# A change to a kernel

A Trainium2 kernel in Tile for eight cores. Each change is traced through the code before it is run; then its result is given, and at the end why.

## The inputs

From the reference program:

~~~python
kernel_name = 'mk_prb_d1_jaxref_r8_c1e1c4'
~~~

The reference program's inputs, by name, type and shape, before any split over the cores:

~~~text
L0_attn_x: bfloat16 [4, 512, 128]
L0_attn_Wq: bfloat16 [128, 128]
L0_attn_Wk: bfloat16 [128, 128]
L0_attn_Wv: bfloat16 [128, 128]
L0_attn_Wo: bfloat16 [128, 128]
L0_attn_W_down_kv: bfloat16 [128, 32]
L0_attn_W_up_k: bfloat16 [32, 128]
L0_attn_W_up_v: bfloat16 [32, 128]
L0_ffn_Wr: bfloat16 [8, 128]
L0_ffn_br: bfloat16 [8]
L0_ffn_W1: bfloat16 [8, 512, 128]
L0_ffn_b1: bfloat16 [8, 512]
L0_ffn_W2: bfloat16 [8, 128, 512]
L0_ffn_b2: bfloat16 [8, 128]
L0_ffn_ln_w: bfloat16 [128]
L0_ffn_ln_b: bfloat16 [128]
~~~

## The kernel

This version passes the check below.

~~~python
import numpy as np
import ml_dtypes
import concourse.bass as bass
import concourse.tile as tile
from concourse import mybir
from concourse.libnrt import PhysicalAddress
from concourse.replica_groups import get_dma_mask_from_physical
from concourse.libnrt import logical_to_physical_core_id
F32 = mybir.dt.float32
BF16 = mybir.dt.bfloat16
ALU = mybir.AluOpType
ACTF = mybir.ActivationFunctionType
C_DECAY = 0.01 * 0.01
NH = 16
E = 8
def input_shard_spec():
    return {"L0_attn_x": (("core_a", "core_b"), None, None)}
def _tables():
    u = np.arange(256)
    c = C_DECAY
    pos = np.exp(c * u)
    neg = np.exp(-c * u)
    rows = np.concatenate([pos, neg])[None, :].astype(np.float32)
    scale = 1.0 / (np.sqrt(np.float32(128.0)) + 1e-8)
    p = np.arange(128)
    cst = np.zeros((128, 260), np.float32)
    for t in (0, 1):
        v = 128 * t + p
        f = pos if t == 0 else neg
        d = np.exp(-c * np.abs(v[:, None] - v[None, :]))
        cst[:, 128 * t:128 * t + 128] = d / (f[v][:, None] * f[v][None, :])
    for q in range(128):
        cst[q, 256 + (q % 32) // 8] = scale
    return rows, cst
def kernel(tc, ins, outs):
    nc = tc.nc
    out = outs[0]
    rows_np, cst_np = _tables()
    rows_d = nc.inline_tensor(rows_np)
    cst_d = nc.inline_tensor(cst_np)
    id_d = nc.inline_tensor(np.eye(128).astype(ml_dtypes.bfloat16))
    ET = mybir.EngineType
    with (
        tc.sbuf_pool(name="c", bufs=1) as cp,
        tc.sbuf_pool(name="w", bufs=2) as wp,
        tc.psum_pool(name="big", bufs=3) as pbig,
        tc.psum_pool(name="sm", bufs=2) as psm,
        tc.manual_schedule(engines={ET.PE, ET.DVE, ET.Activation, ET.Pool, ET.SP}),
    ):
        def S(shape, dt, name):
            return cp.tile(shape, dt, name=name)
        def PF(name):
            return psm.tile([128, 512], F32, name=name, tag="sm")
        def PB(name):
            return psm.tile([128, 512], BF16, name=name, tag="sm")
        V, A, G, T, Y = nc.vector, nc.scalar, nc.gpsimd, nc.tensor, nc.sync
        x_bf = S([128, 4, 128], BF16, "x_bf")
        dec = S([128, 512], F32, "dec")
        ident = S([128, 128], BF16, "ident")
        cst = S([128, 260], F32, "cst")
        diag = cst[:, 0:256]
        mask4 = cst[:, 256:260]
        wr = S([8, 128], BF16, "wr")
        W1T = [S([128, 1, 2048], BF16, "W1Ta"), S([128, 1, 2048], BF16, "W1Tb")]
        W2T = [S([128, 4, 512], BF16, "W2Ta"), S([128, 4, 512], BF16, "W2Tb")]
        b1 = S([128, 128], BF16, "b1")
        wqkv = S([128, 4, 128], BF16, "wqkv")
        wd = S([128, 32], BF16, "wd")
        wu = S([32, 256], BF16, "wu")
        br = S([128, 8], BF16, "br")
        lnw = S([128, 128], BF16, "lnw")
        lnb = S([128, 128], BF16, "lnb")
        b2 = S([128, 128], BF16, "b2")
        zb = S([128, 512], BF16, "zb")
        ones = S([128, 128], BF16, "ones")
        mhalf = S([128, 4], F32, "mhalf")
        eps = S([128, 1], F32, "eps")
        junk = S([128, 1], F32, "junk")
        vA = S([128, 4, NH, 9], BF16, "vA")
        gat = [S([128, 8, 128], BF16, "gat0"), S([128, 8, 128], BF16, "gat1")]
        w1v = ins["L0_ffn_W1"].rearrange("e f h -> (e f) h")
        w2v = ins["L0_ffn_W2"].rearrange("e h f -> (e h) f")
        def row(nm, n):
            return ins[nm].rearrange("(o e) -> o e", o=1).to_broadcast([128, n])
        V.memset(eps[:], 1e-5)
        V.memset(zb[:], 0.0)
        V.memset(b2[:], 0.0)
        Y.dma_start(out=x_bf[:], in_=ins["L0_attn_x"][0].rearrange("(a p) d -> p a d", p=128))
        Y.dma_start(out=W1T[0][:], in_=w1v[0:2048, :], transpose=True)
        A.dma_start(out=ident[:], in_=id_d[:, :])
        A.activation(junk[:], eps[:], ACTF.Sqrt)
        b1v = ins["L0_ffn_b1"].rearrange("e (c f) -> (e c) f", f=128)
        for g in range(2, 4):
            A.dma_start(out=b1[32 * g:32 * g + 32, :], in_=b1v)
        A.dma_start(out=wqkv[:, 1, :], in_=ins["L0_attn_Wk"][:, :])
        A.dma_start(out=wqkv[:, 2, :], in_=ins["L0_attn_Wv"][:, :])
        for g in range(2):
            G.dma_start(out=b1[32 * g:32 * g + 32, :], in_=b1v)
        G.dma_start(out=wr[:], in_=ins["L0_ffn_Wr"][:, :])
        G.dma_start(out=wd[:], in_=ins["L0_attn_W_down_kv"][:, :])
        G.dma_start(out=wu[:, 0:128], in_=ins["L0_attn_W_up_k"][:, :])
        G.dma_start(out=wu[:, 128:256], in_=ins["L0_attn_W_up_v"][:, :])
        G.memset(ones[:], 1.0)
        G.memset(mhalf[:], -0.5)
        G.dma_start(out=br[:], in_=row("L0_ffn_br", 8))
        G.dma_start(out=cst[:], in_=cst_d[:, :])
        G.memset(vA[:], 1.0)
        hv = V.snap(V.partition_id() % 2)
        Y.dma_start(out=dec[:], in_=rows_d[0:1, :].to_broadcast([128, 512]))
        Y.dma_start(out=W1T[1][:], in_=w1v[2048:4096, :], transpose=True)
        Y.dma_start(out=W2T[0][:], in_=w2v[0:512, :], transpose=True)
        Y.dma_start(out=W2T[1][:], in_=w2v[512:1024, :], transpose=True)
        def own(hr, t):
            return x_bf[:, bass.ds(hr * 2 + t, 1), :]
        def oth(hr, t):
            return x_bf[:, bass.ds((1 - hr) * 2 + t, 1), :]
        wps = pbig.tile([128, 1024], F32, name="wps", tag="big")
        for i in range(9):
            T.matmul(wps[:, 0:512], zb[:, 0:128], zb[:], start=True, stop=True)
        ht = T.snap(T.partition_id() % 2)
        st = S([128, 4, 6], F32, "st")
        mv = S([128, 4, 2], F32, "mv")
        ve = S([128, 4], F32, "ve")
        rstd = S([128, 4], F32, "rstd")
        xn = S([128, 4, 128], BF16, "xn")
        xnT = S([128, 512], BF16, "xnT")
        for t in range(2):
            V.bn_stats(st[:, t:t + 1, :], own(hv, t))
        for t in range(2):
            V.bn_aggr(mv[:, t, :], st[:, t, :])
        A.activation(ve[:, 0:2], mv[:, 0:2, 1], ACTF.Sqrt, bias=eps[:])
        A.dma_start(out=wqkv[:, 0, :], in_=ins["L0_attn_Wq"][:, :])
        V.reciprocal(rstd[:, 0:2], ve[:, 0:2])
        for t in range(2):
            V.tensor_scalar(xn[:, t:t + 1, :], own(hv, t), mv[:, t, 0:1], rstd[:, t:t + 1], ALU.subtract, ALU.mult)
        gT = S([128, E, 4, 256], BF16, "gT")
        hps = {}
        def up_tile(e):
            hps[e] = pbig.tile([128, 4, 256], F32, name="hp", tag="big")
        def up_bias(e, first):
            for k in range(2):
                for m in range(2):
                    g = 32 * (2 * k + m)
                    r = g + (e + k) * 4 + 2 * m
                    st_ = first or k == 1
                    T.matmul(hps[e + k][:, 2 * m:2 * m + 2, :], b1[g:g + 32, :], ident[g:g + 32, r:r + 2].unsqueeze(2).to_broadcast([32, 2, 256]), start=st_, stop=not st_)
        def up_mm(e, first):
            for c in range(4):
                f0 = (e % 4) * 512 + c * 128
                T.matmul(hps[e][:, c, :], W1T[e // 4][:, 0, f0:f0 + 128], xnT[:, 0:256], start=(first and c % 2 == 0), stop=(not first and c % 2 == 1))
        def gelu(e):
            A.activation(gT[:, e, :, :], hps[e][:], ACTF.Gelu)
        psn = PB("ps_n")
        for t in range(2):
            T.transpose(psn[:, t * 128:(t + 1) * 128], xn[:, t, :], ident[:])
        V.tensor_copy(xnT[:, 0:256], psn[:, 0:256])
        up_tile(0)
        up_tile(1)
        up_bias(0, True)
        up_mm(0, False)
        up_mm(1, False)
        gelu(0)
        gelu(1)
        for t in range(2):
            V.bn_stats(st[:, 2 + t:3 + t, :], oth(hv, t))
        for t in range(2):
            V.bn_aggr(mv[:, 2 + t, :], st[:, 2 + t, :])
        V.tensor_scalar_add(ve[:, 2:4], mv[:, 2:4, 1], 1e-5)
        G.tensor_tensor(rstd[:, 2:4], ve[:, 2:4], mhalf[:, 0:2], ALU.pow)
        G.dma_start(out=b2[0:8, :], in_=ins["L0_ffn_b2"][:, :])
        G.dma_start(out=lnb[:], in_=row("L0_ffn_ln_b", 128))
        G.dma_start(out=lnw[:], in_=row("L0_ffn_ln_w", 128))
        G.dma_start(out=wqkv[:, 3, :], in_=ins["L0_attn_Wo"][:, :])
        hg = G.snap(G.partition_id() % 2)
        wrT = S([128, 8], BF16, "wrT")
        xT = S([128, 256], BF16, "xT")
        psx = PB("ps_x")
        T.transpose(psx[:, 256:264], wr[:], ident[0:8, 0:8])
        for t in range(2):
            T.transpose(psx[:, t * 128:(t + 1) * 128], own(ht, t), ident[:])
        sT = S([128, 128], BF16, "sT")
        aT = S([32, 128], BF16, "aT")
        mkv = S([128, 256], BF16, "mkv")
        pss = PF("ps_s")
        T.matmul(pss[:, 0:128], wqkv[:, 1, :], ident[:], start=True, stop=False)
        T.matmul(pss[:, 0:128], wqkv[:, 2, :], ident[:], start=False, stop=True)
        V.tensor_copy(wrT[:], psx[:, 256:264])
        V.tensor_copy(xT[:], psx[:, 0:256])
        V.tensor_copy(sT[:], pss[:, 0:128])
        up_tile(2)
        up_mm(2, True)
        for t in range(2):
            V.tensor_scalar(xn[:, 2 + t:3 + t, :], oth(hv, t), mv[:, 2 + t, 0:1], rstd[:, 2 + t:3 + t], ALU.subtract, ALU.mult)
        Sm = S([128, 8], F32, "Sm")
        lg = S([128, 2, 8], F32, "lg")
        lt = S([128, 2, 8], F32, "lt")
        mx = S([128, 2, 8], F32, "mx")
        dd = S([128, 2], F32, "dd")
        th = S([128, 2], F32, "th")
        w2 = S([128, 2], F32, "w2")
        cw = S([128, 8, 2], F32, "cw")
        up_tile(3)
        up_bias(2, False)
        psa = PF("ps_a")
        T.matmul(psa[0:32, 0:128], wd[:], sT[:], start=True, stop=True)
        V.tensor_copy(aT[:], psa[0:32, 0:128])
        rps = PF("rps")
        T.matmul(rps[:, 0:8], ones[:], wrT[:], start=True, stop=True)
        for a in range(2):
            T.matmul(rps[:, 8 + a * 8:16 + a * 8], xT[:, a * 128:(a + 1) * 128], wrT[:], start=True, stop=True)
        V.tensor_copy(Sm[:], rps[:, 0:8])
        for a in range(2):
            V.scalar_tensor_tensor(lt[:, a, :], Sm[:], mv[:, a, 0:1], rps[:, 8 + a * 8:16 + a * 8], ALU.mult, ALU.subtract, reverse1=True)
        for a in range(2):
            V.scalar_tensor_tensor(lg[:, a, :], lt[:, a, :], rstd[:, a:a + 1], br[:], ALU.mult, ALU.add)
        gelu(2)
        up_mm(3, False)
        gelu(3)
        pst = PB("ps_t")
        for t in range(2):
            T.transpose(pst[:, t * 128:(t + 1) * 128], xn[:, 2 + t, :], ident[:])
        V.tensor_copy(xnT[:, 256:512], pst[:, 0:256])
        psm_ = PF("ps_m")
        T.matmul(psm_[:, 0:256], aT[:], wu[:], start=True, stop=True)
        V.tensor_copy(mkv[:], psm_[:, 0:256])
        up_tile(4)
        up_mm(4, True)
        for a in range(2):
            V.max(mx[:, a, :], lg[:, a, :])
        V.tensor_sub(dd[:], mx[:, :, 0], mx[:, :, 1])
        qsb = S([128, 2, 256], BF16, "qsb")
        qm = S([128, 2, 4, 256], BF16, "qm")
        qps = PF("qps")
        T.matmul(qps[:, 0:256], wqkv[:, 0, :], xnT[:, 0:256], start=True, stop=True)
        kT = S([128, 512], BF16, "kT")
        kps = PF("kps")
        T.matmul(kps[:], mkv[:, 0:128], xnT[:], start=True, stop=True)
        dself = dec[:].rearrange("p (b u) -> p b u", b=4)[:, 0::3, :]
        V.tensor_tensor(qsb[:, 0, :].rearrange("p (b u) -> p b u", b=2), qps[:, 0:256].rearrange("p (b u) -> p b u", b=2), dself, ALU.mult)
        V.tensor_tensor(qsb[:, 1, :], qps[:, 0:256], dec[:, bass.ds(hv * 256, 256)], ALU.mult)
        V.tensor_tensor(kT[:, 0:256].rearrange("p (b u) -> p b u", b=2), kps[:, 0:256].rearrange("p (b u) -> p b u", b=2), dself, ALU.mult)
        V.scalar_tensor_tensor(kT[:, 256:512], kps[:, 256:512], float(np.exp(-C_DECAY * 256.0)), dec[:, bass.ds((1 - hv) * 256, 256)], ALU.mult, ALU.mult)
        up_tile(5)
        up_bias(4, False)
        gelu(4)
        up_mm(5, False)
        gelu(5)
        up_tile(6)
        up_mm(6, True)
        for j in range(4):
            V.tensor_scalar(qm[:, :, j, :], qsb[:], mask4[:, j:j + 1], None, ALU.mult)
        vps = PF("vps")
        for t in range(4):
            T.matmul(vps[:, t * 128:(t + 1) * 128], xnT[:, t * 128:(t + 1) * 128], mkv[:, 128:256], start=True, stop=True)
        up_tile(7)
        up_bias(6, False)
        gelu(6)
        up_mm(7, False)
        A.activation(th[:], dd[:], ACTF.Tanh, scale=0.5)
        gelu(7)
        V.tensor_copy(vA[:, :, :, 0:8], vps[:].rearrange("p (t h d) -> p t h d", t=4, h=NH))
        V.tensor_scalar(w2[:], th[:], -0.5, 0.5, ALU.mult, ALU.add)
        for a in range(2):
            V.tensor_scalar(lt[:, a, :], lg[:, a, :], mx[:, a, 1:2], w2[:, a:a + 1], ALU.is_ge, ALU.mult)
            V.tensor_scalar(cw[:, :, a], lg[:, a, :], mx[:, a, 0:1], th[:, a:a + 1], ALU.is_ge, ALU.mult)
        V.tensor_add(cw[:], cw[:], lt[:].rearrange("p a e -> p e a"))
        acc = S([128, 2, 128], F32, "acc")
        xnf = S([128, 2, 128], F32, "xnf")
        xlb = S([128, 2, 128], F32, "xlb")
        for a in range(2):
            G.tensor_scalar(xnf[:, a:a + 1, :], own(hg, a), mv[:, a, 0:1], rstd[:, a:a + 1], ALU.subtract, ALU.mult)
        for a in range(2):
            G.tensor_tensor(xlb[:, a:a + 1, :], own(hg, a), lnb[:].unsqueeze(1), ALU.add)
        for a in range(2):
            G.memset(gat[a][:], 0.0)
        base = S([128, 2, 128], F32, "base")
        fin = [S([128, 128], BF16, "fin0"), S([128, 128], BF16, "fin1")]
        oT = S([128, 2, 128], BF16, "oT")
        yps, tmps = {}, {}
        def moe_down(e):
            if e % 2 == 0:
                yps[e // 2] = psm.tile([128, 4, 128], F32, name="yp", tag="sm")
            yp = yps[e // 2]
            for a in range(2):
                T.matmul(yp[:, (e % 2) * 2 + a, :], ident[:, e:e + 1].to_broadcast([128, 128]), b2[:], start=True, stop=False)
                for c in range(4):
                    T.matmul(yp[:, (e % 2) * 2 + a, :], gT[:, e, c, a * 128:(a + 1) * 128], W2T[e // 4][:, c, (e % 4) * 128:(e % 4 + 1) * 128], start=False, stop=(c == 3))
        def moe_add(k, first=False):
            tmp = wp.tile([128, 4, 128], F32, name="tmp", tag="tmp")
            V.tensor_tensor(tmp[:], yps[k][:], cw[:, 2 * k:2 * k + 2, :].rearrange("p e a -> p (e a)").unsqueeze(2).to_broadcast([128, 4, 128]), ALU.mult)
            for q in range(2):
                G.tensor_tensor(acc[:], xnf[:] if first and q == 0 else acc[:], tmp[:, 2 * q:2 * q + 2, :], ALU.add)
        st2 = S([128, 2, 6], F32, "st2")
        mv2 = S([128, 2, 2], F32, "mv2")
        ve2 = S([128, 2], F32, "ve2")
        rs2 = S([128, 2], F32, "rs2")
        def moe_stats():
            for a in range(2):
                V.bn_stats(st2[:, a, :], acc[:, a, :])
            for a in range(2):
                V.bn_aggr(mv2[:, a, :], st2[:, a, :])
            V.tensor_scalar_add(ve2[:], mv2[:, :, 1], 1e-12)
            G.tensor_tensor(rs2[:], ve2[:], mhalf[:, 0:2], ALU.pow)
        def moe_base():
            V.scalar_tensor_tensor(base[:, 0, :], acc[:, 0, :], mv2[:, 0, 0:1], lnw[:], ALU.subtract, ALU.mult)
            V.scalar_tensor_tensor(base[:, 0, :], base[:, 0, :], rs2[:, 0:1], xlb[:, 0, :], ALU.mult, ALU.add)
            G.tensor_scalar(base[:, 1, :], acc[:, 1, :], mv2[:, 1, 0:1], rs2[:, 1:2], ALU.subtract, ALU.mult)
            G.tensor_tensor(base[:, 1, :], base[:, 1, :], lnw[:], ALU.mult)
            G.tensor_tensor(base[:, 1, :], base[:, 1, :], xlb[:, 1, :], ALU.add)
        tiles = []
        for a in range(2):
            n = [(a, 2, 0), (a, 2, 1), (a, 3, 0), (a, 3, 1), (a, 1 - a, 0), (a, 1 - a, 1)]
            d = [(a, a, 0), (a, a, 1)]
            tiles += [n[0], n[1], n[2], n[3], d[0], n[4], d[1], n[5]]
        NT = len(tiles)
        sps, exs, ops = {}, {}, {}
        def scores(i):
            a, kt, gp = tiles[i]
            var = 1 if kt >= 2 else 0
            sp = pbig.tile([128, 2, 4, 128], F32, name="sp", tag="big")
            sps[i] = sp
            for gg in range(2):
                g = gp * 2 + gg
                T.matmul(sp[:, gg, :, :], kT[32 * g:32 * g + 32, kt * 128:(kt + 1) * 128], qm[32 * g:32 * g + 32, var, :, a * 128:(a + 1) * 128], start=True, stop=True)
            if kt == a:
                V.tensor_tensor(sp[:].rearrange("p g j u -> p (g j) u"), sp[:].rearrange("p g j u -> p (g j) u"), diag[:, a * 128:(a + 1) * 128].unsqueeze(1).to_broadcast([128, 8, 128]), ALU.mult)
        def expo(i):
            ex = wp.tile([128, 8, 128], BF16, name="ex", tag="ex", bufs=4)
            exs[i] = ex
            A.activation(ex[:], sps[i][:].rearrange("p g j u -> p (g j) u"), ACTF.Exp)
        def av(i):
            a, kt, gp = tiles[i]
            if i % 8 == 0:
                ops[a] = PF("op")
            for hh in range(8):
                head = gp * 8 + hh
                T.matmul(ops[a][:, head * 9:head * 9 + 9], exs[i][:, hh, :], vA[:, kt, head, :], start=(i % 8 == 0 and hh == 0), stop=(i % 8 == 7 and hh == 7))
        rcs, ons = {}, {}
        def fin1(a):
            ov = ops[a][:, 0:144].rearrange("p (h d) -> p h d", d=9)
            rc = wp.tile([128, NH, 1], F32, name="rc", tag="rc")
            V.reciprocal(rc[:], ov[:, :, 8:9])
            on = wp.tile([128, NH, 8], BF16, name="on", tag="on")
            V.tensor_tensor(on[:], ov[:, :, 0:8], rc[:].to_broadcast([128, NH, 8]), ALU.mult)
            ons[a] = on
        def fin2(a):
            ps = PB("ps_ot")
            T.transpose(ps[:, 0:128], ons[a][:].rearrange("p h d -> p (h d)"), ident[:])
            V.tensor_copy(oT[:, a, :], ps[:, 0:128])
        def fin3(a):
            ps = PF("ps_f")
            T.matmul(ps[:, 0:128], oT[:, a, :], wqkv[:, 3, :], start=True, stop=True)
            V.tensor_add(fin[a][:], ps[:, 0:128], base[:, a, :])
        outv = out.rearrange("b s d -> (b s) d").rearrange("(r a p) d -> a p r d", r=8, p=128)
        def gather(cc, a):
            recv = cc.sems[a]
            for arm in tc.SwitchCoreId([ET.Pool]):
                rank = arm.logical % 8
                dst = arm.logical - rank
                me = arm.pa.phys
                dphys = logical_to_physical_core_id(dst, arm.node_id_4)
                dpa = PhysicalAddress.from_phys(dphys, node_id=arm.node_id_4)
                mask = get_dma_mask_from_physical(me, dphys)
                cc.remote_dma(gat[a][:, rank, :], fin[a][:], remote_sem=recv, pid=dpa.pnc, routing_id=dpa.rid, dma_engine_mask=mask)
                if rank == 0:
                    tot = 0
                    for r in range(8):
                        tot += bin(get_dma_mask_from_physical(logical_to_physical_core_id(dst + r, arm.node_id_4), dphys)).count("1")
                    cc.wait_inc(recv, tot, acquire=[gat[a][:]])
            Y.dma_start(out=outv[a], in_=gat[a][:])
        def warm(a, n):
            for _ in range(n):
                T.matmul(ops[a][:, 256:512], zb[:, 0:128], zb[:, 0:256], start=False, stop=False)
        with tc.collective(replica_groups=[list(range(8))], shared_outs=[gat[0][:], gat[1][:]], sems=2) as cc:
            scores(0)
            moe_down(0)
            scores(1)
            moe_down(1)
            scores(2)
            moe_add(0, True)
            moe_down(2)
            moe_down(3)
            moe_add(1)
            expo(0)
            expo(1)
            expo(2)
            for k in range(7):
                a = k // 4
                scores(2 * k + 3)
                if k < 6:
                    scores(2 * k + 4)
                av(2 * k)
                if k < 4:
                    moe_down(4 + k)
                else:
                    warm(a, 4)
                if k == 4:
                    fin2(0)
                    moe_stats()
                if k == 5:
                    moe_base()
                    fin3(0)
                warm(a, 2)
                av(2 * k + 1)
                if k == 1:
                    moe_add(2)
                if k == 3:
                    fin1(0)
                    moe_add(3)
                if k == 6:
                    gather(cc, 0)
                expo(2 * k + 3)
                if k < 6:
                    expo(2 * k + 4)
            av(14)
            av(15)
            fin1(1)
            fin2(1)
            fin3(1)
            gather(cc, 1)
~~~

## The check

Each version is built for the chip and then run in the instruction-level simulator with its race detector on. The run must end, and the outputs must be finite and agree with the reference within bounds. A version can fail by a data race, a semaphore race, a deadlock, NaN or inf, wrong values, a read of memory that it has not written, or a refusal by the build. The simulator fills memory that was never written with NaN and refuses most reads of bytes that still belong to an earlier tile. Tile gives a tile its slot at its first write; tiles of one tag take their slots in the order in which the code first writes them, while other ready work may be reordered; a deadlock over slots is found when the kernel is built.

## Change 1, to the kernel above

~~~diff
--- before.py
+++ after.py
@@ -77,13 +77,15 @@
         eps = S([128, 1], F32, "eps")
         junk = S([128, 1], F32, "junk")
         vA = S([128, 4, NH, 9], BF16, "vA")
-        gat = [S([128, 8, 128], BF16, "gat0"), S([128, 8, 128], BF16, "gat1")]
+        gat = [nc.dram_tensor("gat%d" % a, [8, 128, 128], BF16) for a in range(2)]
         w1v = ins["L0_ffn_W1"].rearrange("e f h -> (e f) h")
         w2v = ins["L0_ffn_W2"].rearrange("e h f -> (e h) f")
         def row(nm, n):
             return ins[nm].rearrange("(o e) -> o e", o=1).to_broadcast([128, n])
         V.memset(eps[:], 1e-5)
         V.memset(zb[:], 0.0)
+        zf = S([128, 1024], BF16, "zf")
+        G.memset(zf[:], 0.0)
         V.memset(b2[:], 0.0)
         Y.dma_start(out=x_bf[:], in_=ins["L0_attn_x"][0].rearrange("(a p) d -> p a d", p=128))
         Y.dma_start(out=W1T[0][:], in_=w1v[0:2048, :], transpose=True)
@@ -115,9 +117,9 @@
         def oth(hr, t):
             return x_bf[:, bass.ds((1 - hr) * 2 + t, 1), :]
         wps = pbig.tile([128, 1024], F32, name="wps", tag="big")
-        for i in range(9):
+        ht = T.snap(T.partition_id() % 2)
+        for i in range(8):
             T.matmul(wps[:, 0:512], zb[:, 0:128], zb[:], start=True, stop=True)
-        ht = T.snap(T.partition_id() % 2)
         st = S([128, 4, 6], F32, "st")
         mv = S([128, 4, 2], F32, "mv")
         ve = S([128, 4], F32, "ve")
@@ -272,7 +274,7 @@
         for a in range(2):
             G.tensor_tensor(xlb[:, a:a + 1, :], own(hg, a), lnb[:].unsqueeze(1), ALU.add)
         for a in range(2):
-            G.memset(gat[a][:], 0.0)
+            Y.dma_start(out=gat[a].rearrange("(r k) p d -> (r p d)", k=1).rearrange("(q f) -> q f", q=128), in_=zf[:])
         base = S([128, 2, 128], F32, "base")
         fin = [S([128, 128], BF16, "fin0"), S([128, 128], BF16, "fin1")]
         oT = S([128, 2, 128], BF16, "oT")
@@ -351,7 +353,7 @@
             ps = PF("ps_f")
             T.matmul(ps[:, 0:128], oT[:, a, :], wqkv[:, 3, :], start=True, stop=True)
             V.tensor_add(fin[a][:], ps[:, 0:128], base[:, a, :])
-        outv = out.rearrange("b s d -> (b s) d").rearrange("(r a p) d -> a p r d", r=8, p=128)
+        outv = out.rearrange("b s d -> (b s d)").rearrange("(r a q) -> a r q", r=8, a=2)
         def gather(cc, a):
             recv = cc.sems[a]
             for arm in tc.SwitchCoreId([ET.Pool]):
@@ -361,17 +363,17 @@
                 dphys = logical_to_physical_core_id(dst, arm.node_id_4)
                 dpa = PhysicalAddress.from_phys(dphys, node_id=arm.node_id_4)
                 mask = get_dma_mask_from_physical(me, dphys)
-                cc.remote_dma(gat[a][:, rank, :], fin[a][:], remote_sem=recv, pid=dpa.pnc, routing_id=dpa.rid, dma_engine_mask=mask)
+                cc.remote_dma(gat[a][rank, :, :], fin[a][:], remote_sem=recv, pid=dpa.pnc, routing_id=dpa.rid, dma_engine_mask=mask)
                 if rank == 0:
                     tot = 0
                     for r in range(8):
                         tot += bin(get_dma_mask_from_physical(logical_to_physical_core_id(dst + r, arm.node_id_4), dphys)).count("1")
-                    cc.wait_inc(recv, tot, acquire=[gat[a][:]])
-            Y.dma_start(out=outv[a], in_=gat[a][:])
+                    cc.wait_inc(recv, tot, acquire=[gat[a][:, :, :]])
+            Y.dma_start(out=outv[a], in_=gat[a].rearrange("r p d -> r (p d)"))
         def warm(a, n):
             for _ in range(n):
                 T.matmul(ops[a][:, 256:512], zb[:, 0:128], zb[:, 0:256], start=False, stop=False)
-        with tc.collective(replica_groups=[list(range(8))], shared_outs=[gat[0][:], gat[1][:]], sems=2) as cc:
+        with tc.collective(replica_groups=[list(range(8))], shared_outs=[gat[0][:, :, :], gat[1][:, :, :]], sems=2) as cc:
             scores(0)
             moe_down(0)
             scores(1)
~~~

### Trace

1. Hunks in order.
 - `gat` changes from two SBUF tiles [128, 8, 128] BF16 to `nc.dram_tensor("gat%d" % a, [8, 128, 128], BF16)`.
 - `zf` [128, 1024] BF16 is new in SBUF and cleared by Pool.
 - `ht` is snapped before the warm-up loop, which shrinks from 9 to 8 matmuls on `wps`.
 - The Pool memsets of `gat` become DMAs on `Y` from `zf`.
 - `outv` gets shape [a, r, q].
 - `remote_dma` writes `gat[a][rank, :, :]`, `acquire` and `shared_outs` name the DRAM views, and the final `Y` DMA reads `gat[a].rearrange("r p d -> r (p d)")`.

2. Sizes first. The old `gat` cost 2 x 8 x 128 x 2 = 4096 bytes per partition. `zf` costs 1024 x 2 = 2048. SBUF use falls by 2 KiB and PSUM is unchanged.

3. Warm-up and `ht`. `wps` is written by `T.matmul(wps[:, 0:512], zb[:, 0:128], zb[:], start=True, stop=True)` and read nowhere, so eight trips or nine change no value. Each starts its own group over bank 0 of its slot. `zb` is set by `V.memset(zb[:], 0.0)` above. `ht` is first used in `own(ht, t)` at the `psx` transposes, well after its new place. Nothing is lost here.

4. Is `zf` written before it is read? `G.memset(zf[:], 0.0)` covers all 1024 columns of 128 partitions. The readers are the two `Y.dma_start(... in_=zf[:])`, which stand much later and depend on a tracked SBUF tensor, so a wait on Pool is generated. Pool goes on to its `b1` DMAs; `zf` is not rewritten, so no later write can meet the reads. Pool may write SBUF, and the memory rule is met.

5. Element counts of the zero fill. `gat[a]` holds 8 x 128 x 128 = 131072 elements; `"(q f) -> q f", q=128` gives [128, 1024], equal to `zf`. The fill therefore covers every byte of both DRAM tensors, and ranks 1 to 7, which receive nothing, would copy zeros rather than unwritten memory.

6. The form of that view: `gat[a].rearrange("(r k) p d -> (r p d)", k=1)`. The left side names r, k, p and d; the right side names r, p and d only. Axis k is introduced with size 1 and then vanishes. Every other pattern in the kernel keeps the same names on both sides, for example `"(o e) -> o e"` with o=1, `"e (c f) -> (e c) f"`, `"b s d -> (b s d)"`, `"p e a -> p (e a)"`, `"(r a q) -> a r q"`. Even unit-sized `o` is kept on the right. Is a dropped unit axis accepted? In the usual meaning of this notation an identifier on one side only is an error, whatever its size. No printed line shows a dropped name being accepted. The Trainium skill does not say. This line runs on every core while the kernel is being traced, so if it is refused nothing later is met. This stays open as a serious suspicion.

7. Remote write. For rank 0, `gat[a][0, :, :]` is [128, 128], the source `fin[a][:]` is [128, 128]; for rank 3 the offset is 3 x 16384 elements; for rank 7 it is 7 x 16384, ending at 131072. In bounds and disjoint across ranks. The masks are as before, so `tot`, a sum of the masks' bit counts, still counts the same increments.

8. Is the destination address valid on the peer? The call supplies `pid=dpa.pnc, routing_id=dpa.rid` and a local tensor. An SBUF offset means the same place in each core. A plain `dram_tensor` is a core's own HBM allocation, and no argument marks it as shared with peers. The Trainium skill's page on debugging hangs mentions a remote DMA into HBM, so the chip permits that kind of write; whether `remote_dma` resolves a peer's private DRAM tensor, or checks that the destination is SBUF, is not in the printed lines. This is a second place where the builder could refuse.

9. Ordering of the zero fill against peers' writes. The fill is traced before `with tc.collective(... shared_outs=[gat[0][:, :, :], gat[1][:, :, :]] ...)`, and the collective's entry covers those regions, so a peer's write should come after the fill completes provided DRAM accesses are tracked like tile accesses. The machinery is not printed. DMAs on one queue are not ordered in completion, as the Trainium skill's DMA page states, so this rests on a wait on the fill's semaphore, not on the queue.

10. Ordering of the final read. On rank 0, `cc.wait_inc(recv, tot, acquire=[gat[a][:, :, :]])` precedes `Y.dma_start(out=outv[a], in_=gat[a]...)`. Pool waits on `recv`; `Y` must then wait for Pool through the acquired region. If raw DRAM tensors have an access history, the edge exists; if not, `Y` reads early and races. The printed lines name the same tensor in both, so the edge is plausible. On the other ranks the fill orders the read in the same manner.

11. Output shapes. `"b s d -> (b s d)"` then `"(r a q) -> a r q"` with r=8, a=2 gives q = 128 x 128 = 16384; row (r, a, p, d) lies at r x 32768 + a x 16384 + p x 128 + d, the same places as the old `outv`. The source `r (p d)` is [8, 16384]. Each row is 32 KiB contiguous, and the slowest dim 8 gives k = 8 engines with few descriptors, far below 65,535. Values would be right.

12. Transposes against remote writes. The new fills on `Y` are ordinary copies after the four transposing loads, and a transpose beside ordinary DMAs needs nothing. The remote data sends still begin only in iteration k == 6, when both `W2T` halves have been read by `moe_down`, so each sender's own transposes have landed before its data sends.

13. Weighing. Shapes, offsets, counts and values close. What remains lies in the builder: the pattern that drops `k`, met first and identically on every core, and then a private DRAM tensor as a remote destination. A race through untracked DRAM ranks behind those, since it needs both to be accepted. The forecast is a refusal while the kernel is built, with moderate confidence because a unit axis might be tolerated.

Verdict before the run: the build refuses it (chance of passing: 36 in 100).

### Result

The version passed the check.

## Why change 1 passed

A near version produced NaN or inf:

~~~text
concourse.bass_interp.WorkerFailure: Worker process crashed during simulation: 3 (exit code 1), 4 (exit code 1)
Worker 3 raised bass_rust.NonfiniteError: gat0 has 131072 nan elements, 100%
(The other workers' errors are in this exception's `raised`, and on stderr.)
~~~

From that version to this one:

~~~diff
--- before.py
+++ after.py
@@ -85,4 +85,6 @@
         V.memset(eps[:], 1e-5)
         V.memset(zb[:], 0.0)
+        zf = S([128, 1024], BF16, "zf")
+        G.memset(zf[:], 0.0)
         V.memset(b2[:], 0.0)
         Y.dma_start(out=x_bf[:], in_=ins["L0_attn_x"][0].rearrange("(a p) d -> p a d", p=128))
@@ -272,4 +274,6 @@
         for a in range(2):
             G.tensor_tensor(xlb[:, a:a + 1, :], own(hg, a), lnb[:].unsqueeze(1), ALU.add)
+        for a in range(2):
+            Y.dma_start(out=gat[a].rearrange("(r k) p d -> (r p d)", k=1).rearrange("(q f) -> q f", q=128), in_=zf[:])
         base = S([128, 2, 128], F32, "base")
         fin = [S([128, 128], BF16, "fin0"), S([128, 128], BF16, "fin1")]
~~~

The risk lies in the move of `gat` to `nc.dram_tensor`. Only rank 0 receives slices, since every send goes to `dst = arm.logical - rank`, yet every core runs `Y.dma_start(out=outv[a], in_=gat[a].rearrange("r p d -> r (p d)"))`. On ranks 1 to 7 nothing remote ever fills the tensor, and the old Pool memset of `gat` is gone.

What keeps it right is `G.memset(zf[:], 0.0)` followed by the `Y.dma_start` from `zf` into each `gat[a]`. The source holds 128 x 1024 = 131072 elements and the destination 8 x 128 x 128 = 131072, so the fill covers the whole tensor.

The near version lacks exactly these two pieces. Its message, "gat0 has 131072 nan elements, 100%", is the entire first tensor, unwritten; the code's only read of `gat[0]` is that output DMA, and a core other than rank 0 receives nothing into it. The message shows workers 3 and 4 crashed, and names the tensor but not the reading instruction. The rule that unwritten memory is NaN comes from the check's description.

On rank 0 the read waits for the announced count because `acquire=[gat[a][:, :, :]]` names the buffer it reads.

On a chip. No chip run of this version is shown, and a pass in the simulator leaves that open.

The trace in hindsight. Step 6 went wrong. It quoted `gat[a].rearrange("(r k) p d -> (r p d)", k=1)` and took the dropped name `k` as an error from the usual meaning of the notation, with no printed rule of this builder. The axis has size 1 and the element count stays 131072; the run shows the pattern accepted. The printed code could not prove that, but gave no ground to rank a refusal first.

Step 8's doubt also fell away: a DRAM destination was accepted by the builder and simulator. Its remark that no argument marks the tensor as shared with peers passed over `shared_outs=[gat[0][:, :, :], gat[1][:, :, :]]`, which names both tensors to the collective.

Step 10 said that Pool waits on `recv` and `Y` then waits for Pool. That is false: by default `cc.wait_inc` executes nothing and holds no engine. The output read itself waits for the count because it touches the acquired buffer.

Step 12 considered only each sender's own transposes, not those of the receiving core. Step 5 did close the fault of the near version, without giving it weight in step 13.

To carry over. When a gather buffer moves from SBUF to a DRAM tensor and every core copies it out, check that a fill covers the whole tensor on cores that receive nothing, and that the acquired view names the tensor the copy reads.
